# A change to a kernel

A Trainium2 kernel in raw Bass. Each change is traced through the code before it is run; then its result is given, and at the end why.

## The inputs

From the reference program:

~~~python
kernel_name = 'mk_gnn_preln_d1_gnn_r32_4359fb'
_drawn_inputs = setup_inputs
def setup_inputs(seed: int=0):
    np.random.seed(seed)
    _w = jnp.asarray
    def _rec_inputs():
        import jax
        import jax.numpy as jnp
        _gk = jax.random.key(seed)
        x = -0.0003713 + 1 * jax.random.normal(jax.random.fold_in(_gk, 1), (3125, 128), jnp.float32)
        _s = jax.random.randint(jax.random.fold_in(_gk, 2), (25000,), 0, 3125, jnp.int32)
        _d = jax.random.randint(jax.random.fold_in(_gk, 3), (25000,), 0, 3125, jnp.int32)
        _loop = jnp.arange(3125, dtype=jnp.int32)
        src = jnp.concatenate([_s, _d, _loop])
        dst = jnp.concatenate([_d, _s, _loop])
        _o = jnp.argsort(dst, stable=True)
        src = src[_o]
        dst = dst[_o]
        edge_attr_32 = 0.000312547 + 1.00004 * jax.random.normal(jax.random.fold_in(_gk, 11), (53125, 32), jnp.float32)
        return (x, src, dst, edge_attr_32)
    x, src, dst, edge_attr_32 = _rec_inputs()
    def _L0_gnn_setup():
        import jax, jax.numpy as jnp
        import numpy as np
        N = 3125
        E = 15625
        C_IN = 128
        C_OUT = 128
        C_EDGE = 32
        MESSAGE_STEPS = 2
        def _xavier(key, fan_in, fan_out):
            limit = float(np.sqrt(6.0 / (fan_in + fan_out)))
            return jax.random.uniform(key, (fan_in, fan_out), jnp.float32, -limit, limit)
        key = jax.random.key(seed)
        k = jax.random.split(key, 6)
        x = jax.random.normal(k[0], (N, C_IN), jnp.float32)
        edge_index = jax.random.randint(k[1], (2, E), 0, N, jnp.int64)
        edge_attr = jax.random.normal(k[2], (E, C_EDGE), jnp.float32)
        We1 = _xavier(k[3], 2 * C_IN + C_EDGE, C_OUT)
        be1 = jnp.zeros((C_OUT,), jnp.float32)
        We2 = _xavier(k[4], C_OUT, C_OUT)
        be2 = jnp.zeros((C_OUT,), jnp.float32)
        bias = jnp.zeros((C_OUT,), jnp.float32)
        return {'x': x, 'edge_index': edge_index, 'edge_attr': edge_attr, 'We1': We1, 'be1': be1, 'We2': We2, 'be2': be2, 'bias': bias}
    _L0_gnn_all = _L0_gnn_setup()
    _L0_gnn_in = {k: v for k, v in _L0_gnn_all.items() if k in ('We1', 'be1', 'We2', 'be2', 'bias')}
    del _L0_gnn_all
    return {'x': x, 'src': src, 'dst': dst, 'edge_attr_32': edge_attr_32, 'L0_gnn_We1': _L0_gnn_in['We1'], 'L0_gnn_be1': _L0_gnn_in['be1'], 'L0_gnn_We2': _L0_gnn_in['We2'], 'L0_gnn_be2': _L0_gnn_in['be2'], 'L0_gnn_bias': _L0_gnn_in['bias']}
def setup_inputs(seed=0):
    import zlib
    import numpy as np
    out = dict(_drawn_inputs(seed))
    spreads = {'L0_gnn_be1': (0.0, 0.1), 'L0_gnn_be2': (0.0, 0.1), 'L0_gnn_bias': (0.0, 0.1)}
    factors = {}
    for name, (base, spread) in spreads.items():
        noise = np.random.default_rng([zlib.crc32(name.encode()), seed]).standard_normal(out[name].shape)
        drawn = base * np.exp(spread * noise) if base else spread * noise
        out[name] = jnp.asarray(drawn.astype(out[name].dtype))
    for name, factor in factors.items():
        out[name] = (out[name] * factor).astype(out[name].dtype)
    return out
~~~

## The kernel

This version passes the check below. Parts that the changes do not touch are left out, as marked.

~~~python
import concourse.bass as bass
from concourse import mybir
from contextlib import ExitStack
N = 3125
E = 53125
C = 128
CE = 32
STEPS = 2
P = 128
NODE_TILES = -(-N // P)
NP = NODE_TILES * P
TILES = 4
EDGE_GROUP = TILES * P
GROUPS = -(-E // EDGE_GROUP)
EP = GROUPS * EDGE_GROUP
WINDOW = 64
U = 4
ITERS = GROUPS // U
LAG = 3
BY_PE = [1, 1]
PE_GROUP = 2
PARTS = 3
MB = 2
BATCH = 4
BATCHES = [(b, min(BATCH, NODE_TILES - b)) for b in range(0, NODE_TILES, BATCH)]
K_PRE = WINDOW + CE + 1
CHUNK = NP // 8
EPS = 1e-5
LOOP_TILES = ITERS - LAG
TAIL_TILES = NODE_TILES - LOOP_TILES
TURNS = LOOP_TILES + 1
assert GROUPS % U == 0 and NP % 8 == 0 and CHUNK <= 512 and TAIL_TILES == 2 and N + WINDOW <= NP
def gnn_kernel(nc, x, src_groups, dst_groups, dst_row, src_row, group_base, edge_t, we1, be1, we2, be2, bias, p_tab, q_tab, out):
    fp32, bf16, i32, i16 = mybir.dt.float32, mybir.dt.bfloat16, mybir.dt.int32, mybir.dt.int16
    ALU = mybir.AluOpType
    ACT = mybir.ActivationFunctionType
    AX = mybir.AxisListType
# ... lines 38 to 41 left out
    with ctx:
        def sb(name, shape, dt=fp32):
            return ctx.enter_context(nc.sbuf_tensor(name, shape, dt))
        def sem(name):
            return ctx.enter_context(nc.semaphore(name))
# ... lines 47 to 59 left out
        tile_out = sb("tile_out", [P, TAIL_TILES, 2, C])
# ... lines 61 to 73 left out
        lhs = sb("lhs", [K_PRE, U, EDGE_GROUP])
# ... lines 75 to 77 left out
        gath = sb("gath", [P, U, TILES, C])
        act_in = sb("act_in", [P, U, TILES, C])
        onehot = sb("onehot", [P, U, TILES, WINDOW])
        node_ids = sb("node_ids", [P, NODE_TILES, P], i16)
        src_rows = sb("src_rows", [P, max(BY_PE) * P], i32)
        src_rows16 = sb("src_rows16", [P, max(BY_PE) * P], i16)
        src_onehot = sb("src_onehot", [P, max(BY_PE), NODE_TILES, P], bf16)
        p_parts = [sb(f"p_parts{s}", [P, NODE_TILES, PARTS, C], bf16) for s in range(STEPS)]
        rest = [sb(f"rest{k}", [P, BATCH, C]) for k in range(2)]
        dst_f = sb("dst_f", [P, TILES])
        onehot_all = norm[:, :, :].rearrange("p t c -> p (t c)")
        bank = [ctx.enter_context(nc.psum_tensor(f"bank{b}", [P, 512], fp32)) for b in range(8)]
# ... lines 90 to 117 left out
        window_in = [sem(f"window_in{u}") for u in range(U)]
        idx_in = [sem(f"idx_in{u}") for u in range(U)]
        groups_started = sem("groups_started")
        gath_zero = sem("gath_zero")
        ids_ready = sem("ids_ready")
        srcrow_in = sem("srcrow_in")
        src16_ready = sem("src16_ready")
        src_onehot_ready = sem("src_onehot_ready")
        first_parts = sem("first_parts")
        parts_ready = sem("parts_ready")
        gathered = [sem(f"gathered{u}") for u in range(U)]
        picks_built = sem("picks_built")
# ... lines 130 to 132 left out
        relu_done = sem("relu_done")
# ... lines 134 to 145 left out
        updated = sem("updated")
# ... lines 147 to 149 left out
        tile_staged = sem("tile_staged")
        stored = sem("stored")
        marker = sb("marker", [1, 1])
        TABLE_DMAS = [len(BATCHES)] + [TURNS] * (STEPS - 1)
        W_DMAS, T_DMAS = 4 + 2 * U, 2
        block = ctx.enter_context(nc.Block())
        by_dma = [[TILES - (BY_PE[s] if u == PE_GROUP else 0) for u in range(U)] for s in range(STEPS)]
        def rows_before(s, i, u):
            return sum(by_dma[r][u] for r in range(s)) * ITERS + by_dma[s][u] * i
        def outside_flag(eng):
            eng.wait_ge(outside_ready, 1)
            return eng.value_load(outside[0:1, 0:1], min_val=0, max_val=1)
        @block.sync
        def _(sp):
            def load_x(b, t0, n):
                sp.dma_start(x_sb[:, t0:t0 + n, :], x_v[:, t0:t0 + n, :]).then_inc(x_in[b], 16)
            load_x(0, *BATCHES[0])
            sp.dma_start(dst_pt[:, :, :], dst_groups).then_inc(tables_in, 16)
            sp.dma_start(base_all[:, :], group_base.to_broadcast([P, GROUPS])).then_inc(tables_in, 16)
            for b in range(1, len(BATCHES)):
                load_x(b, *BATCHES[b])
            sp.dma_start(w1sd[:, :, :], we1[0:2 * C, :].rearrange("(k p) c -> p k c", k=2)).then_inc(weights_in, 16)
            for u in range(U):
                sp.dma_start(rhs[WINDOW:WINDOW + CE, u, :], we1[2 * C:2 * C + CE, :]).then_inc(weights_in, 16)
                sp.dma_start(rhs[WINDOW + CE:K_PRE, u, :], be1).then_inc(weights_in, 16)
            sp.dma_start(w2[:, :], we2).then_inc(weights_in, 16)
# ... lines 176 to 193 left out
            def load_src_row(s, i, first):
                if not first:
                    sp.wait_ge(src16_ready, s * ITERS + i)
                n = BY_PE[s] * P
                end = (PE_GROUP + 1) * EDGE_GROUP
                sp.dma_start(src_rows[:, 0:n], src_row[bass.ds(i, 1), end - n:end].to_broadcast([P, n])
                             ).then_inc(srcrow_in, 16)
            def load_window(s, i, u):
                base = sp.value_load(base_all[0:1, bass.ds(i * U + u, 1)], min_val=0, max_val=N)
                sp.dma_start(rhs[0:WINDOW, u, :], q_tab[s][bass.ds(base, WINDOW), :]).then_inc(window_in[u], 16)
            def general_group(s, g):
                seq = s * GROUPS + g
                sp.wait_ge(gen_group_done, seq + 1)
                sp.dma_start(src_idx[:, 0, :], src_groups[:, bass.ds(g, 1), :].rearrange("p g j -> p (g j)")
                             ).then_inc(gen_in, 16)
                sp.dma_start(src_idx[:, 1, :], dst_groups[:, bass.ds(g, 1), :].rearrange("p g j -> p (g j)")
                             ).then_inc(gen_in, 16)
                sp.dma_start(lhs[WINDOW:WINDOW + CE, 0, :], edge_t[:, bass.ds(g * EDGE_GROUP, EDGE_GROUP)]
                             ).then_inc(gen_in, 16)
# ... lines 213 to 233 left out
        def _(pool):
            nc.gpsimd.memset(ident[:, :], 0.0).then_inc(ident_zero, 1)
            pool.wait_ge(ident_zero, 1)
            nc.gpsimd.affine_select(out=ident[:, :], in_=ident[:, :], compare_op=ALU.not_equal, fill=1.0, base=0,
                                    pattern=[[-1, P]], channel_multiplier=1).then_inc(ident_ready, 1)
            nc.gpsimd.iota(iota_part[:, :], pattern=[[0, 1]], base=0, channel_multiplier=1,
                           allow_small_or_imprecise_dtypes=True)
            nc.gpsimd.iota(iota_nodes[:, 0:WINDOW], pattern=[[1, WINDOW]], base=0, channel_multiplier=0,
                           allow_small_or_imprecise_dtypes=True)
            nc.gpsimd.memset(eps[:, :], EPS)
            nc.gpsimd.memset(ones[:, :], 1.0).then_inc(consts_ready, 1)
            pool.wait_ge(consts_ready, 1)
            nc.gpsimd.iota(first_node[:, :, :].rearrange("p (i u) j -> p i (u j)", u=U), pattern=[[P, ITERS], [0, U * TILES]],
                           base=-(LAG - 1) * P, channel_multiplier=0, allow_small_or_imprecise_dtypes=True).then_inc(ids_ready, 1)
            pool.wait_ge(ids_ready, 1)
            nc.gpsimd.memset(lhs[WINDOW + CE:K_PRE, :, :], 1.0).then_inc(bias_ready, 1)
            pool.wait_ge(bias_ready, 1)
            nc.gpsimd.memset(gath[:, PE_GROUP, TILES - max(BY_PE):TILES, :], 0.0).then_inc(gath_zero, 1)
            nc.gpsimd.iota(node_ids[:, :, :], pattern=[[P, NODE_TILES], [0, P]], base=0, channel_multiplier=1,
                           allow_small_or_imprecise_dtypes=True).then_inc(ids_ready, 1)
            for s in range(STEPS):
                nc.gpsimd.memset(msgT[s][:, :], 0.0).then_inc(msg_zero, 1)
            def windowed_group(s, i, u, first):
                if not first:
                    pool.wait_ge(sum_done, s * GROUPS + i * U + u - U + 1)
                pool.wait_ge(idx_in[u], 16 * (s * ITERS + i + 1))
                pool.sem_inc(groups_started, 1)
                for j in range(by_dma[s][u]):
                    nc.gpsimd.indirect_dma_start(gath[:, u, j, :], None, p_tab[s],
                                                 bass.IndirectOffsetOnAxis(ap=src_idx[:, u, j:j + 1], axis=0)
                                                 ).then_inc(gathered[u], 16)
            def general_group(s, g):
                seq = s * GROUPS + g
                pool.wait_ge(gen_in, 48 * (seq + 1))
                pool.sem_inc(groups_started, 1)
                for k, tab in enumerate((p_tab[s], q_tab[s])):
                    for j in range(TILES):
                        nc.gpsimd.indirect_dma_start(gath[:, k, j, :], None, tab,
                                                     bass.IndirectOffsetOnAxis(ap=src_idx[:, k, j:j + 1], axis=0)
                                                     ).then_inc(gen_gathered, 16)
            flag = outside_flag(pool)
            pool.wait_ge(gath_zero, 1)
            for s in range(STEPS):
                pool.wait_ge(p_stored[s], 16 * TABLE_DMAS[s])
                with pool.If(flag == 0):
                    for u in range(U):
                        windowed_group(s, 0, u, s == 0)
                    with pool.Fori(1, ITERS) as i:
                        for u in range(U):
                            windowed_group(s, i, u, False)
                with pool.Else():
                    pool.wait_ge(q_stored[s], 16 * TABLE_DMAS[s])
                    if s == 0:
                        nc.gpsimd.iota(iota_nodes[:, :], pattern=[[1, NP]], base=0, channel_multiplier=0,
                                       allow_small_or_imprecise_dtypes=True).then_inc(all_nodes_ready, 1)
                    with pool.Fori(0, GROUPS) as g:
                        general_group(s, g)
        @block.scalar
        def _(act):
            def stage_table(b, t0, n, banks, prod, staged, to):
                act.wait_ge(prod, b + 1)
                nc.scalar.activation(to[:, t0:t0 + n, :],
                                     bank[banks + b % 2][:, 0:n * C].rearrange("p (t c) -> p t c", c=C), ACT.Copy
                                     ).then_inc(staged, 1)
            def store_q(b, t0, n):
                act.wait_ge(q_staged, b + 1)
                act.dma_start(q_v[0][:, t0:t0 + n, :], norm[:, t0:t0 + n, :]).then_inc(q_stored[0], 16)
            def part_first(t0, n):
                nc.scalar.activation(p_parts[0][:, t0:t0 + n, 0, :], stage[:, t0:t0 + n, :], ACT.Copy
                                     ).then_inc(first_parts, 1)
            def root(b, t0, n):
                act.wait_ge(stats_done, b + 1)
                nc.scalar.activation(rstd[:, t0:t0 + n, :], mv[:, t0:t0 + n, 1:2], ACT.Sqrt, bias=eps[:, :]
                                     ).then_inc(std_done, 1)
# ... lines 308 to 328 left out
            store_q(len(BATCHES) - 1, *BATCHES[-1])
            nc.scalar.activation(deg_one[:, :], iota_part[0:2, :].to_broadcast([2, NP]), ACT.Copy).then_inc(deg_ready, 1)
            def relu_group(s, i, u):
                act.wait_ge(sum_done, s * GROUPS + i * U + u + 1)
                nc.scalar.activation(act_in[:, u, :, :], act_in[:, u, :, :], ACT.Relu).then_inc(relu_done, 1)
            def send_tiles(s, t, first, n=1, split=False):
# ... lines 335 to 337 left out
                if s < STEPS - 1:
                    if not first:
                        act.wait_ge(p_stored[s + 1], 16 * t)
                        act.wait_ge(q_stored[s + 1], 16 * t)
                        if split:
                            act.wait_ge(parts_ready, len(BATCHES) + t)
                    nc.scalar.activation(tile_out[:, 0:n, :, :], bank[7][:, 0:n * 2 * C].rearrange(
                        "p (t k c) -> p t k c", t=n, k=2), ACT.Copy).then_inc(tile_staged, 1)
                    act.wait_ge(tile_staged, seq + 1)
                    for k, (tab, is_stored) in enumerate(((p_tab, p_stored), (q_tab, q_stored))):
                        act.dma_start(tab[s + 1][rows, :].rearrange("(t p) c -> p t c", t=n), tile_out[:, 0:n, k, :]
# ... lines 349 to 352 left out
                else:
                    if not first:
                        act.wait_ge(stored, 16 * t)
                    nc.scalar.activation(tile_out[:, 0:n, 0, :], bank[7][:, 0:n * C].rearrange(
                        "p (t c) -> p t c", t=n), ACT.Copy).then_inc(tile_staged, 1)
                    act.wait_ge(tile_staged, seq + 1)
                    act.dma_start(out[rows, :].rearrange("(t p) c -> p t c", t=n), tile_out[:, 0:n, 0, :]
                                  ).then_inc(stored, 16)
            def narrow_src_row(s, i, first):
                turn = s * ITERS + i
                act.wait_ge(srcrow_in, 16 * (turn + 1))
                if not first:
                    act.wait_ge(src_onehot_ready, turn)
                n = BY_PE[s] * P
                nc.scalar.activation(src_rows16[:, 0:n], src_rows[:, 0:n], ACT.Copy).then_inc(src16_ready, 1)
            def windowed_iteration(s, i, tile, first_tile=False, last=False):
                for u in range(U):
                    if u == U - 1 and tile:
                        send_tiles(s, i - LAG, first_tile, split=True)
                    if u == PE_GROUP and not last:
                        narrow_src_row(s, i + 1, False)
                    if u == PE_GROUP and last and s < STEPS - 1:
                        narrow_src_row(s + 1, 0, False)
                    relu_group(s, i, u)
# ... lines 377 to 398 left out
        def _(pe):
            pe.wait_ge(ident_ready, 1)
            pe.wait_ge(consts_ready, 1)
            def project(which, b, t0, n, prod, staged):
                if b >= 2:
                    pe.wait_ge(staged, b - 1)
                for j in range(n):
                    t = t0 + j
                    last = nc.tensor.matmul(bank[2 * which + b % 2][:, j * C:(j + 1) * C],
                                            hT[:, t * P:(t + 1) * P], w1sd[:, which, :], start=True, stop=True)
                last.then_inc(prod, 1)
            def transpose(b, t0, n):
                pe.wait_ge(norm_done, b + 1)
                if b >= 2:
                    pe.wait_ge(hT0_done, b - 1)
                for j in range(n):
                    last = nc.tensor.transpose(bank[4 + b % 2][:, j * P:(j + 1) * P], norm[:, t0 + j, :], ident[:, :])
                last.then_inc(transposed, 1)
            for b, (t0, n) in enumerate(BATCHES):
# ... lines 418 to 420 left out
                if b >= 1:
                    pe.wait_ge(hT0_done, b)
                    project(0, b - 1, *BATCHES[b - 1], p_prod, p_staged)
            pe.wait_ge(hT0_done, len(BATCHES))
            project(0, len(BATCHES) - 1, *BATCHES[-1], p_prod, p_staged)
            pe.wait_ge(extremes_ready, 1)
# ... lines 427 to 430 left out
            def pre_activation(s, i, u, first):
                done = s * GROUPS + i * U + u
                pe.wait_ge(window_in[u], 32 * (s * ITERS + i + 1))
                pe.wait_ge(picks_built, done + 1)
                if not first:
                    pe.wait_ge(sum_done, done - U + 1)
                for j in range(by_dma[s][u]):
                    last = nc.tensor.matmul(bank[u][:, j * C:(j + 1) * C], lhs[:, u, j * P:(j + 1) * P], rhs[:, u, :],
                                            start=True, stop=True)
                if u == PE_GROUP:
                    pe.wait_ge(src_onehot_ready, s * ITERS + i + 1)
                    for m in range(BY_PE[s]):
                        j = TILES - BY_PE[s] + m
                        o = bank[u][:, j * C:(j + 1) * C]
                        nc.tensor.matmul(o, lhs[:, u, j * P:(j + 1) * P], rhs[:, u, :], start=True, stop=False)
                        for t in range(NODE_TILES):
                            for part in range(PARTS):
                                last = nc.tensor.matmul(o, src_onehot[:, m, t, :], p_parts[s][:, t, part, :], start=False,
                                                        stop=(t, part) == (NODE_TILES - 1, PARTS - 1))
                last.then_inc(pre_done, 1)
            def sum_messages(s, seq, u, first):
                pe.wait_ge(sum_onehot_built, seq + 1)
                pe.wait_ge(relu_done, seq + 1)
                if not first:
                    pe.wait_ge(msgs_added, seq - MB + 1)
                m = bank[4 + u % MB]
                for j in range(TILES):
                    last = nc.tensor.matmul(m[:, 0:WINDOW], act_in[:, u, j, :], onehot[:, u, j, :],
                                            start=(j == 0), stop=(j == TILES - 1))
                if s == 0:
                    for j in range(TILES):
                        half = onehot[:, u, j, :].bitcast(bf16).rearrange("p (n two) -> p n two", two=2)[:, :, 1]
                        last = nc.tensor.matmul(m[0:1, WINDOW:2 * WINDOW],
                                                ones[:, :].bitcast(bf16)[:, 1:2], half,
                                                start=(j == 0), stop=(j == TILES - 1))
                last.then_inc(msgs_summed, 1)
            def update_tiles(s, t, first, n=1):
                nodes = bass.ds(t * P, n * P)
                if not first:
                    pe.wait_ge(updated, s * TURNS + t)
                rows = 1 if s < STEPS - 1 else 2
                nc.tensor.matmul(bank[6][:, 0:n * P], w2[:, :], msgT[s][:, nodes], start=True, stop=False)
                nc.tensor.matmul(bank[6][:, 0:n * P], tail_rows[0:rows, :], deg_one[0:rows, nodes],
                                 start=False, stop=True).then_inc(update_prod, 1)
            def finish_tiles(s, t, first, n=1):
                seq = s * TURNS + t
                pe.wait_ge(updated, seq + 1)
                if not first:
                    pe.wait_ge(tile_staged, seq)
                for j in range(n):
                    h = h_tile[:, j * P:(j + 1) * P]
                    if s < STEPS - 1:
                        last = nc.tensor.matmul(bank[7][:, j * 2 * C:(j + 1) * 2 * C], h,
                                                w1sd[:, :, :].rearrange("p k c -> p (k c)"), start=True, stop=True)
                    else:
                        o = bank[7][:, j * C:(j + 1) * C]
                        nc.tensor.matmul(o, h, ident[:, :], start=True, stop=False)
                        last = nc.tensor.matmul(o, ident[:, :],
                                                x_sb[:, bass.ds(t + j, 1), :].rearrange("p t c -> p (t c)"),
                                                start=False, stop=True)
                last.then_inc(tile_prod, 1)
            def windowed_iteration(s, i, first, tile, first_tile=False):
                for u in range(U):
                    if u == U - 1 and tile:
                        pe.wait_ge(msgs_added, s * GROUPS + i * U)
                        update_tiles(s, i - LAG, first_tile and s == 0)
                    if first and u == PE_GROUP:
                        pe.wait_ge(parts_ready, len(BATCHES) + s * TURNS)
                    pre_activation(s, i, u, first and s == 0)
                    if u >= 2 or not first:
                        seq = s * GROUPS + i * U + u - 2
                        sum_messages(s, seq, (u - 2) % U, first and s == 0 and u - 2 < MB)
                if tile:
                    finish_tiles(s, i - LAG, first_tile and s == 0)
            def general_group(s, g):
                seq = s * GROUPS + g
                pe.wait_ge(gen_in, 48 * (seq + 1))
                for j in range(TILES):
                    last = nc.tensor.matmul(bank[0][:, j * C:(j + 1) * C],
                                            lhs[WINDOW:K_PRE, 0, j * P:(j + 1) * P],
                                            rhs[WINDOW:K_PRE, 0, :], start=True, stop=True)
                last.then_inc(gen_pre, 1)
                per_group = TILES * (2 if s == 0 else 1)
                sums_before = g * per_group + (0 if s == 0 else 2 * TILES * GROUPS)
                for j in range(TILES):
                    pe.wait_ge(gen_onehot, seq * TILES + j + 1)
                    for k in range(8):
                        last = nc.tensor.matmul(bank[k][:, 0:CHUNK], act_in[:, 0, j, :],
                                                onehot_all[:, k * CHUNK:(k + 1) * CHUNK], start=True, stop=True)
                    last.then_inc(gen_summed, 1)
                    if s == 0:
                        pe.wait_ge(gen_added, sums_before + 2 * j + 1)
                        for k in range(8):
                            last = nc.tensor.matmul(bank[k][0:1, 0:CHUNK], ones[:, :],
                                                    onehot_all[:, k * CHUNK:(k + 1) * CHUNK], start=True, stop=True)
                        last.then_inc(gen_summed, 1)
            flag = outside_flag(pe)
            pe.wait_ge(bias_ready, 1)
            pe.wait_ge(p_staged, len(BATCHES))
            pe.wait_ge(q_staged, len(BATCHES))
            for s in range(STEPS):
                with pe.If(flag == 0):
                    windowed_iteration(s, 0, True, False)
                    with pe.Fori(1, LAG) as i:
                        windowed_iteration(s, i, False, False)
                    windowed_iteration(s, LAG, False, True, True)
# ... lines 537 to 541 left out
                with pe.Else():
                    with pe.Fori(0, GROUPS) as g:
                        general_group(s, g)
                    pe.wait_ge(step_done, s + 1)
                    update_tiles(s, 0, s == 0)
                    finish_tiles(s, 0, s == 0)
                    with pe.Fori(1, LOOP_TILES) as t:
                        update_tiles(s, t, False)
                        finish_tiles(s, t, False)
                update_tiles(s, LOOP_TILES, False, TAIL_TILES)
                finish_tiles(s, LOOP_TILES, False, TAIL_TILES)
        @block.vector
        def _(dve):
            chain = [0]
            def link(ins):
                chain[0] += 1
                ins.then_inc(dve_chain, 1)
                dve.wait_ge(dve_chain, chain[0])
            def tile_stats(b, t0, n):
                dve.wait_ge(x_in[b], 16)
                for t in range(t0, t0 + n):
                    last = nc.vector.bn_stats(stats[:, t, :], x_sb[:, t, :])
                last.then_inc(stats_link, 1)
            def tile_variance(b, t0, n):
                dve.wait_ge(stats_link, b + 1)
                for t in range(t0, t0 + n):
                    last = nc.vector.bn_aggr(mv[:, t, :], stats[:, t, :])
                last.then_inc(stats_done, 1)
            def invert_std(b, t0, n):
                dve.wait_ge(std_done, b + 1)
                nc.vector.reciprocal(rstd[:, t0:t0 + n, :], rstd[:, t0:t0 + n, :]).then_inc(rstd_ready, 1)
            def normalize(b, t0, n):
                dve.wait_ge(stats_done, b + 1)
                dve.wait_ge(rstd_ready, b + 1)
                for t in range(t0, t0 + n):
                    last = nc.vector.tensor_scalar(norm[:, t, :], x_sb[:, t, :], mv[:, t, 0:1], rstd[:, t, :],
                                                   ALU.subtract, ALU.mult)
                last.then_inc(norm_done, 1)
# ... lines 580 to 606 left out
            dve.wait_ge(outside_sum, 1)
            nc.vector.tensor_scalar(outside[:, :], bank[7][0:1, 0:1], 1.0, None, ALU.min).then_inc(outside_ready, 1)
            def split(parts, src, seq):
                n = src.shape[1]
                r = [rest[k][:, 0:n, :] for k in range(2)]
                out = [parts[:, :, k, :] for k in range(PARTS)]
                nc.vector.tensor_tensor(r[0], src, out[0], ALU.subtract).then_inc(split_link, 1)
                dve.wait_ge(split_link, 2 * seq + 1)
                nc.vector.tensor_scalar(out[1], r[0], 1.0, None, ALU.mult).then_inc(split_link, 1)
                dve.wait_ge(split_link, 2 * seq + 2)
                nc.vector.tensor_tensor(out[2], r[0], out[1], ALU.subtract).then_inc(parts_ready, 1)
            def split_tiles(s, t, n=1):
                dve.wait_ge(first_parts, len(BATCHES) + t + 1)
                dve.wait_ge(parts_ready, len(BATCHES) + t)
                split(p_parts[s + 1][:, bass.ds(t, n), :, :], tile_out[:, 0:n, 0, :],
                      len(BATCHES) + t)
            def build_src_onehot(s, i, first):
                dve.wait_ge(src16_ready, s * ITERS + i + 1)
                for m in range(BY_PE[s]):
                    last = nc.vector.tensor_tensor(
                        src_onehot[:, m, :, :],
                        src_rows16[:, m * P:(m + 1) * P].unsqueeze(1).to_broadcast([P, NODE_TILES, P]),
                        node_ids[:, :, :], ALU.is_equal)
                last.then_inc(src_onehot_ready, 1)
            def build_picks(s, i, u, first):
                k = i * U + u
                done = s * GROUPS + k
                dve.wait_ge(dstrow_in[u], 16 * (s * ITERS + i + 1))
                if not first:
                    dve.wait_ge(pre_done, done - U + 1)
                nc.vector.tensor_scalar(lhs[0:WINDOW, u, :], dst_rows[:, u, :],
                                        window_node[:, bass.ds(k, 1)], None, ALU.is_equal).then_inc(picks_built, 1)
            def build_sum_onehot(s, i, u, first):
                k = i * U + u
                if not first:
                    dve.wait_ge(msgs_summed, s * GROUPS + k - U + 1)
                nc.vector.tensor_tensor(onehot[:, u, :, :],
                                        rel[:, bass.ds(k, 1), :].rearrange("p g j -> p (g j)").unsqueeze(2)
                                        .to_broadcast([P, TILES, WINDOW]),
                                        iota_nodes[:, 0:WINDOW].unsqueeze(1).to_broadcast([P, TILES, WINDOW]),
                                        ALU.is_equal).then_inc(sum_onehot_built, 1)
            def add_gathered(s, seq, it, u, first):
                dve.wait_ge(pre_done, seq + 1)
                dve.wait_ge(gathered[u], 16 * it)
                if not first:
                    dve.wait_ge(msgs_summed, seq - U + 2)
                nc.vector.tensor_tensor(act_in[:, u, :, :].rearrange("p j c -> p (j c)"), bank[u][:, :],
                                        gath[:, u, :, :].rearrange("p j c -> p (j c)"), ALU.add
                                        ).then_inc(sum_done, 1)
            def window_base(k):
                return dve.value_load(base_all[0:1, bass.ds(k, 1)], min_val=0, max_val=N)
            def add_messages(s, base, seq, u, first):
                dve.wait_ge(msgs_summed, seq + 1)
                if not first:
                    dve.wait_ge(msgs_added, seq)
                if s == 0:
                    nc.vector.tensor_tensor(deg_one[0:1, bass.ds(base, WINDOW)], deg_one[0:1, bass.ds(base, WINDOW)],
                                            bank[4 + u % MB][0:1, WINDOW:2 * WINDOW], ALU.add)
                nc.vector.tensor_tensor(msgT[s][:, bass.ds(base, WINDOW)], msgT[s][:, bass.ds(base, WINDOW)],
                                        bank[4 + u % MB][:, 0:WINDOW], ALU.add).then_inc(msgs_added, 1)
            def update_h(s, t, first, n=1):
                seq = s * TURNS + t
                nodes = bass.ds(t * P, n * P)
                h = h_tile[:, 0:n * P]
                dve.wait_ge(update_prod, seq + 1)
                if not first:
                    dve.wait_ge(tile_prod, seq)
                    dve.wait_ge(h_kept, seq if s == 0 else TURNS)
                nc.vector.tensor_tensor(h, hT[:, nodes], bank[6][:, 0:n * P], ALU.add).then_inc(updated, 1)
                if s < STEPS - 1:
                    dve.wait_ge(updated, seq + 1)
                    nc.vector.tensor_scalar(hT[:, nodes], h, 1.0, None, ALU.mult).then_inc(h_kept, 1)
            def windowed_iteration(s, i, first, tile, first_tile=False, last=False):
                for u in range(U):
                    if u < U - 1 or not last:
                        ahead = u + 1
                        build_picks(s, i + ahead // U, ahead % U, first and s == 0 and ahead < U)
                    build_sum_onehot(s, i, u, first and s == 0)
                    if u == U - 1 and tile and not first_tile and s < STEPS - 1:
                        split_tiles(s, i - LAG - 1)
                    if u >= 1 or not first:
                        seq = s * GROUPS + i * U + u - 1
                        it = rows_before(s, i + (u >= 1), (u - 1) % U)
                        add_gathered(s, seq, it, (u - 1) % U, first and s == 0)
                    if u >= 3 or not first:
                        k = i * U + u - 3
                        add_messages(s, window_base(k), s * GROUPS + k, (u - 3) % U, first and s == 0 and u == 3)
                    if u == PE_GROUP + 1 and not last:
                        build_src_onehot(s, i + 1, False)
                    if u == 1 and first and s > 0:
                        split_tiles(s - 1, LOOP_TILES, TAIL_TILES)
                if tile:
                    update_h(s, i - LAG, first_tile and s == 0)
            def general_group(s, g):
                seq = s * GROUPS + g
                dve.wait_ge(gen_pre, seq + 1)
                dve.wait_ge(gen_gathered, 2 * TILES * 16 * (seq + 1))
                nc.vector.tensor_copy(dst_f[:, :], src_idx[:, 1, :])
                a = act_in[:, 0, :, :].rearrange("p j c -> p (j c)")
                glink(nc.vector.tensor_tensor(a, bank[0][:, :], gath[:, 0, :, :].rearrange("p j c -> p (j c)"),
                                              ALU.add), s, g)
                glink(nc.vector.tensor_tensor(a, a, gath[:, 1, :, :].rearrange("p j c -> p (j c)"), ALU.add), s, g)
                glink(nc.vector.tensor_scalar(a, a, 0.0, None, ALU.max), s, g)
                per_group = TILES * (2 if s == 0 else 1)
                sums_before = g * per_group + (0 if s == 0 else 2 * TILES * GROUPS)
                for j in range(TILES):
                    nc.vector.tensor_scalar(onehot_all[:, :], iota_nodes[:, :], dst_f[:, j:j + 1], None,
                                            ALU.is_equal).then_inc(gen_onehot, 1)
                    n = j * (2 if s == 0 else 1)
                    dve.wait_ge(gen_summed, sums_before + n + 1)
                    for k in range(8):
                        m = msgT[s][:, k * CHUNK:(k + 1) * CHUNK]
                        last = nc.vector.tensor_tensor(m, m, bank[k][:, 0:CHUNK], ALU.add)
                    last.then_inc(gen_added, 1)
                    dve.wait_ge(gen_added, sums_before + n + 1)
                    if s == 0:
                        dve.wait_ge(gen_summed, sums_before + n + 2)
                        for k in range(8):
                            d = deg_one[0:1, k * CHUNK:(k + 1) * CHUNK]
                            last = nc.vector.tensor_tensor(d, d, bank[k][0:1, 0:CHUNK], ALU.add)
                        last.then_inc(gen_added, 1)
                        dve.wait_ge(gen_added, sums_before + n + 2)
                nc.vector.memset(marker[:, :], 0.0).then_inc(gen_group_done, 1)
            links = [0]
            def glink(ins, s, g):
                ins.then_inc(gen_link, 1)
                links[0] = links[0] % 3 + 1
                dve.wait_ge(gen_link, 3 * (s * GROUPS + g) + links[0])
            def split_first(batches):
                for b in batches:
                    t0, n = BATCHES[b]
                    dve.wait_ge(first_parts, b + 1)
                    if b >= 1:
                        dve.wait_ge(parts_ready, b)
                    split(p_parts[0][:, t0:t0 + n, :, :], stage[:, t0:t0 + n, :], b)
            flag = outside_flag(dve)
            dve.wait_ge(msg_zero, STEPS)
            for s in range(STEPS):
                with dve.If(flag == 0):
                    if s == 0:
                        dve.wait_ge(gath_zero, 1)
                        split_first(range(0, 3))
                    build_picks(s, 0, 0, s == 0)
                    if s == 0:
                        dve.wait_ge(ids_ready, 2)
                        split_first(range(3, len(BATCHES)))
                        dve.wait_ge(deg_ready, 1)
                    build_src_onehot(s, 0, s == 0)
                    windowed_iteration(s, 0, True, False)
                    with dve.Fori(1, LAG) as i:
                        windowed_iteration(s, i, False, False)
# ... lines 758 to 781 left out
def kernel(x, src, dst, edge_attr_32, L0_gnn_We1, L0_gnn_be1, L0_gnn_We2, L0_gnn_be2, L0_gnn_bias):
# ... lines 783 to 785 left out
    def padded(a, rows, fill=0):
        a = np.asarray(a)
        return np.concatenate([a, np.full((rows - a.shape[0], *a.shape[1:]), fill, a.dtype)])
# ... lines 789 to 803 left out
    args = {k: nc.dram_tensor(k, a.shape, mybir.dt.from_np(a.dtype), kind="ExternalInput").ap()
            for k, a in arrays.items()}
    tables = {k: [nc.dram_tensor(f"{k}{s}", (NP, C), mybir.dt.float32, kind="Internal").ap() for s in range(STEPS)]
              for k in ("p_tab", "q_tab")}
    out = nc.dram_tensor("out", (NP, C), mybir.dt.float32, kind="ExternalOutput").ap()
# ... lines 809 to 811 left out
~~~

## The check

Each version is built for the chip and then run in the instruction-level simulator with its race detector on. The run must end, and the outputs must be finite and agree with the reference within bounds. A version can fail by a data race, a semaphore race, a deadlock, NaN or inf, wrong values, a read of memory that it has not written, or a refusal by the build. The simulator fills memory that was never written with NaN and refuses most reads of bytes that still belong to an earlier tile.

## Change 1, to the kernel above

~~~diff
--- before.py
+++ after.py
@@ -17,7 +17,6 @@
 U = 4
 ITERS = GROUPS // U
 LAG = 3
-BY_PE = [1, 1]
 PE_GROUP = 2
 PARTS = 3
 MB = 2
@@ -79,9 +78,9 @@
         act_in = sb("act_in", [P, U, TILES, C])
         onehot = sb("onehot", [P, U, TILES, WINDOW])
         node_ids = sb("node_ids", [P, NODE_TILES, P], i16)
-        src_rows = sb("src_rows", [P, max(BY_PE) * P], i32)
-        src_rows16 = sb("src_rows16", [P, max(BY_PE) * P], i16)
-        src_onehot = sb("src_onehot", [P, max(BY_PE), NODE_TILES, P], bf16)
+        src_rows = sb("src_rows", [P, P], i32)
+        src_rows16 = sb("src_rows16", [P, P], i16)
+        src_onehot = sb("src_onehot", [P, NODE_TILES, P], bf16)
         p_parts = [sb(f"p_parts{s}", [P, NODE_TILES, PARTS, C], bf16) for s in range(STEPS)]
         rest = [sb(f"rest{k}", [P, BATCH, C]) for k in range(2)]
         dst_f = sb("dst_f", [P, TILES])
@@ -118,11 +117,12 @@
         window_in = [sem(f"window_in{u}") for u in range(U)]
         idx_in = [sem(f"idx_in{u}") for u in range(U)]
         groups_started = sem("groups_started")
-        gath_zero = sem("gath_zero")
         ids_ready = sem("ids_ready")
         srcrow_in = sem("srcrow_in")
         src16_ready = sem("src16_ready")
         src_onehot_ready = sem("src_onehot_ready")
+        rows_fetched = sem("rows_fetched")
+        rows_joined = sem("rows_joined")
         first_parts = sem("first_parts")
         parts_ready = sem("parts_ready")
         gathered = [sem(f"gathered{u}") for u in range(U)]
@@ -153,9 +153,10 @@
         TABLE_DMAS = [len(BATCHES)] + [TURNS] * (STEPS - 1)
         W_DMAS, T_DMAS = 4 + 2 * U, 2
         block = ctx.enter_context(nc.Block())
-        by_dma = [[TILES - (BY_PE[s] if u == PE_GROUP else 0) for u in range(U)] for s in range(STEPS)]
+        by_dma = [TILES - (u == PE_GROUP) for u in range(U)]
+        fetched = bank[7][:, 0:PARTS * C]
         def rows_before(s, i, u):
-            return sum(by_dma[r][u] for r in range(s)) * ITERS + by_dma[s][u] * i
+            return by_dma[u] * (s * ITERS + i)
         def outside_flag(eng):
             eng.wait_ge(outside_ready, 1)
             return eng.value_load(outside[0:1, 0:1], min_val=0, max_val=1)
@@ -194,9 +195,8 @@
             def load_src_row(s, i, first):
                 if not first:
                     sp.wait_ge(src16_ready, s * ITERS + i)
-                n = BY_PE[s] * P
                 end = (PE_GROUP + 1) * EDGE_GROUP
-                sp.dma_start(src_rows[:, 0:n], src_row[bass.ds(i, 1), end - n:end].to_broadcast([P, n])
+                sp.dma_start(src_rows[:, :], src_row[bass.ds(i, 1), end - P:end].to_broadcast([P, P])
                              ).then_inc(srcrow_in, 16)
             def load_window(s, i, u):
                 base = sp.value_load(base_all[0:1, bass.ds(i * U + u, 1)], min_val=0, max_val=N)
@@ -248,7 +248,6 @@
             pool.wait_ge(ids_ready, 1)
             nc.gpsimd.memset(lhs[WINDOW + CE:K_PRE, :, :], 1.0).then_inc(bias_ready, 1)
             pool.wait_ge(bias_ready, 1)
-            nc.gpsimd.memset(gath[:, PE_GROUP, TILES - max(BY_PE):TILES, :], 0.0).then_inc(gath_zero, 1)
             nc.gpsimd.iota(node_ids[:, :, :], pattern=[[P, NODE_TILES], [0, P]], base=0, channel_multiplier=1,
                            allow_small_or_imprecise_dtypes=True).then_inc(ids_ready, 1)
             for s in range(STEPS):
@@ -258,7 +257,7 @@
                     pool.wait_ge(sum_done, s * GROUPS + i * U + u - U + 1)
                 pool.wait_ge(idx_in[u], 16 * (s * ITERS + i + 1))
                 pool.sem_inc(groups_started, 1)
-                for j in range(by_dma[s][u]):
+                for j in range(by_dma[u]):
                     nc.gpsimd.indirect_dma_start(gath[:, u, j, :], None, p_tab[s],
                                                  bass.IndirectOffsetOnAxis(ap=src_idx[:, u, j:j + 1], axis=0)
                                                  ).then_inc(gathered[u], 16)
@@ -272,7 +271,6 @@
                                                      bass.IndirectOffsetOnAxis(ap=src_idx[:, k, j:j + 1], axis=0)
                                                      ).then_inc(gen_gathered, 16)
             flag = outside_flag(pool)
-            pool.wait_ge(gath_zero, 1)
             for s in range(STEPS):
                 pool.wait_ge(p_stored[s], 16 * TABLE_DMAS[s])
                 with pool.If(flag == 0):
@@ -341,7 +339,7 @@
                         act.wait_ge(q_stored[s + 1], 16 * t)
                         if split:
                             act.wait_ge(parts_ready, len(BATCHES) + t)
-                    nc.scalar.activation(tile_out[:, 0:n, :, :], bank[7][:, 0:n * 2 * C].rearrange(
+                    nc.scalar.activation(tile_out[:, 0:n, :, :], bank[6][:, 0:n * 2 * C].rearrange(
                         "p (t k c) -> p t k c", t=n, k=2), ACT.Copy).then_inc(tile_staged, 1)
                     act.wait_ge(tile_staged, seq + 1)
                     for k, (tab, is_stored) in enumerate(((p_tab, p_stored), (q_tab, q_stored))):
@@ -353,7 +351,7 @@
                 else:
                     if not first:
                         act.wait_ge(stored, 16 * t)
-                    nc.scalar.activation(tile_out[:, 0:n, 0, :], bank[7][:, 0:n * C].rearrange(
+                    nc.scalar.activation(tile_out[:, 0:n, 0, :], bank[6][:, 0:n * C].rearrange(
                         "p (t c) -> p t c", t=n), ACT.Copy).then_inc(tile_staged, 1)
                     act.wait_ge(tile_staged, seq + 1)
                     act.dma_start(out[rows, :].rearrange("(t p) c -> p t c", t=n), tile_out[:, 0:n, 0, :]
@@ -363,8 +361,7 @@
                 act.wait_ge(srcrow_in, 16 * (turn + 1))
                 if not first:
                     act.wait_ge(src_onehot_ready, turn)
-                n = BY_PE[s] * P
-                nc.scalar.activation(src_rows16[:, 0:n], src_rows[:, 0:n], ACT.Copy).then_inc(src16_ready, 1)
+                nc.scalar.activation(src_rows16[:, :], src_rows[:, :], ACT.Copy).then_inc(src16_ready, 1)
             def windowed_iteration(s, i, tile, first_tile=False, last=False):
                 for u in range(U):
                     if u == U - 1 and tile:
@@ -434,20 +431,19 @@
                 pe.wait_ge(picks_built, done + 1)
                 if not first:
                     pe.wait_ge(sum_done, done - U + 1)
-                for j in range(by_dma[s][u]):
+                for j in range(TILES):
                     last = nc.tensor.matmul(bank[u][:, j * C:(j + 1) * C], lhs[:, u, j * P:(j + 1) * P], rhs[:, u, :],
                                             start=True, stop=True)
-                if u == PE_GROUP:
-                    pe.wait_ge(src_onehot_ready, s * ITERS + i + 1)
-                    for m in range(BY_PE[s]):
-                        j = TILES - BY_PE[s] + m
-                        o = bank[u][:, j * C:(j + 1) * C]
-                        nc.tensor.matmul(o, lhs[:, u, j * P:(j + 1) * P], rhs[:, u, :], start=True, stop=False)
-                        for t in range(NODE_TILES):
-                            for part in range(PARTS):
-                                last = nc.tensor.matmul(o, src_onehot[:, m, t, :], p_parts[s][:, t, part, :], start=False,
-                                                        stop=(t, part) == (NODE_TILES - 1, PARTS - 1))
                 last.then_inc(pre_done, 1)
+            def fetch_rows(s, i, first):
+                pe.wait_ge(src_onehot_ready, s * ITERS + i + 1)
+                if not first:
+                    pe.wait_ge(rows_joined, s * ITERS + i)
+                for t in range(NODE_TILES):
+                    last = nc.tensor.matmul(fetched, src_onehot[:, t, :],
+                                            p_parts[s][:, t, :, :].rearrange("p k c -> p (k c)"),
+                                            start=(t == 0), stop=(t == NODE_TILES - 1))
+                last.then_inc(rows_fetched, 1)
             def sum_messages(s, seq, u, first):
                 pe.wait_ge(sum_onehot_built, seq + 1)
                 pe.wait_ge(relu_done, seq + 1)
@@ -467,23 +463,21 @@
             def update_tiles(s, t, first, n=1):
                 nodes = bass.ds(t * P, n * P)
                 if not first:
-                    pe.wait_ge(updated, s * TURNS + t)
+                    pe.wait_ge(tile_staged, s * TURNS + t)
                 rows = 1 if s < STEPS - 1 else 2
                 nc.tensor.matmul(bank[6][:, 0:n * P], w2[:, :], msgT[s][:, nodes], start=True, stop=False)
                 nc.tensor.matmul(bank[6][:, 0:n * P], tail_rows[0:rows, :], deg_one[0:rows, nodes],
                                  start=False, stop=True).then_inc(update_prod, 1)
-            def finish_tiles(s, t, first, n=1):
+            def finish_tiles(s, t, n=1):
                 seq = s * TURNS + t
                 pe.wait_ge(updated, seq + 1)
-                if not first:
-                    pe.wait_ge(tile_staged, seq)
                 for j in range(n):
                     h = h_tile[:, j * P:(j + 1) * P]
                     if s < STEPS - 1:
-                        last = nc.tensor.matmul(bank[7][:, j * 2 * C:(j + 1) * 2 * C], h,
+                        last = nc.tensor.matmul(bank[6][:, j * 2 * C:(j + 1) * 2 * C], h,
                                                 w1sd[:, :, :].rearrange("p k c -> p (k c)"), start=True, stop=True)
                     else:
-                        o = bank[7][:, j * C:(j + 1) * C]
+                        o = bank[6][:, j * C:(j + 1) * C]
                         nc.tensor.matmul(o, h, ident[:, :], start=True, stop=False)
                         last = nc.tensor.matmul(o, ident[:, :],
                                                 x_sb[:, bass.ds(t + j, 1), :].rearrange("p t c -> p (t c)"),
@@ -494,14 +488,16 @@
                     if u == U - 1 and tile:
                         pe.wait_ge(msgs_added, s * GROUPS + i * U)
                         update_tiles(s, i - LAG, first_tile and s == 0)
-                    if first and u == PE_GROUP:
-                        pe.wait_ge(parts_ready, len(BATCHES) + s * TURNS)
                     pre_activation(s, i, u, first and s == 0)
+                    if u == PE_GROUP and not (first and s > 0):
+                        if first:
+                            pe.wait_ge(parts_ready, len(BATCHES))
+                        fetch_rows(s, i, first)
                     if u >= 2 or not first:
                         seq = s * GROUPS + i * U + u - 2
                         sum_messages(s, seq, (u - 2) % U, first and s == 0 and u - 2 < MB)
                 if tile:
-                    finish_tiles(s, i - LAG, first_tile and s == 0)
+                    finish_tiles(s, i - LAG)
             def general_group(s, g):
                 seq = s * GROUPS + g
                 pe.wait_ge(gen_in, 48 * (seq + 1))
@@ -530,6 +526,9 @@
             pe.wait_ge(q_staged, len(BATCHES))
             for s in range(STEPS):
                 with pe.If(flag == 0):
+                    if s > 0:
+                        pe.wait_ge(parts_ready, len(BATCHES) + s * TURNS)
+                        fetch_rows(s, 0, False)
                     windowed_iteration(s, 0, True, False)
                     with pe.Fori(1, LAG) as i:
                         windowed_iteration(s, i, False, False)
@@ -544,12 +543,12 @@
                         general_group(s, g)
                     pe.wait_ge(step_done, s + 1)
                     update_tiles(s, 0, s == 0)
-                    finish_tiles(s, 0, s == 0)
+                    finish_tiles(s, 0)
                     with pe.Fori(1, LOOP_TILES) as t:
                         update_tiles(s, t, False)
-                        finish_tiles(s, t, False)
+                        finish_tiles(s, t)
                 update_tiles(s, LOOP_TILES, False, TAIL_TILES)
-                finish_tiles(s, LOOP_TILES, False, TAIL_TILES)
+                finish_tiles(s, LOOP_TILES, TAIL_TILES)
         @block.vector
         def _(dve):
             chain = [0]
@@ -620,14 +619,16 @@
                 dve.wait_ge(parts_ready, len(BATCHES) + t)
                 split(p_parts[s + 1][:, bass.ds(t, n), :, :], tile_out[:, 0:n, 0, :],
                       len(BATCHES) + t)
-            def build_src_onehot(s, i, first):
+            def build_src_onehot(s, i):
                 dve.wait_ge(src16_ready, s * ITERS + i + 1)
-                for m in range(BY_PE[s]):
-                    last = nc.vector.tensor_tensor(
-                        src_onehot[:, m, :, :],
-                        src_rows16[:, m * P:(m + 1) * P].unsqueeze(1).to_broadcast([P, NODE_TILES, P]),
-                        node_ids[:, :, :], ALU.is_equal)
-                last.then_inc(src_onehot_ready, 1)
+                nc.vector.tensor_tensor(src_onehot[:, :, :],
+                                        src_rows16[:, :].unsqueeze(1).to_broadcast([P, NODE_TILES, P]),
+                                        node_ids[:, :, :], ALU.is_equal).then_inc(src_onehot_ready, 1)
+            def join_rows(s, i):
+                dve.wait_ge(rows_fetched, s * ITERS + i + 1)
+                nc.vector.tensor_reduce(gath[:, PE_GROUP, TILES - 1, :], fetched.rearrange("p (k c) -> p c k", k=PARTS),
+                                        AX.X, ALU.add).then_inc(rows_joined, 1)
+                dve.wait_ge(rows_joined, s * ITERS + i + 1)
             def build_picks(s, i, u, first):
                 k = i * U + u
                 done = s * GROUPS + k
@@ -687,14 +688,14 @@
                     if u >= 1 or not first:
                         seq = s * GROUPS + i * U + u - 1
                         it = rows_before(s, i + (u >= 1), (u - 1) % U)
+                        if u - 1 == PE_GROUP:
+                            join_rows(s, i)
                         add_gathered(s, seq, it, (u - 1) % U, first and s == 0)
                     if u >= 3 or not first:
                         k = i * U + u - 3
                         add_messages(s, window_base(k), s * GROUPS + k, (u - 3) % U, first and s == 0 and u == 3)
                     if u == PE_GROUP + 1 and not last:
-                        build_src_onehot(s, i + 1, False)
-                    if u == 1 and first and s > 0:
-                        split_tiles(s - 1, LOOP_TILES, TAIL_TILES)
+                        build_src_onehot(s, i + 1)
                 if tile:
                     update_h(s, i - LAG, first_tile and s == 0)
             def general_group(s, g):
@@ -744,14 +745,15 @@
             for s in range(STEPS):
                 with dve.If(flag == 0):
                     if s == 0:
-                        dve.wait_ge(gath_zero, 1)
                         split_first(range(0, 3))
                     build_picks(s, 0, 0, s == 0)
                     if s == 0:
                         dve.wait_ge(ids_ready, 2)
                         split_first(range(3, len(BATCHES)))
                         dve.wait_ge(deg_ready, 1)
-                    build_src_onehot(s, 0, s == 0)
+                    build_src_onehot(s, 0)
+                    if s > 0:
+                        split_tiles(s - 1, LOOP_TILES, TAIL_TILES)
                     windowed_iteration(s, 0, True, False)
                     with dve.Fori(1, LAG) as i:
                         windowed_iteration(s, i, False, False)
~~~

### Trace

1. Hunks in order.
- `BY_PE` is removed; `src_rows`, `src_rows16` become [P, P] and `src_onehot` becomes [P, 25, P].
- `gath_zero` is removed; `rows_fetched` and `rows_joined` are new.
- `by_dma` = [4, 4, 3, 4]; `fetched = bank[7][:, 0:384]`; `rows_before` is rewritten.
- `load_src_row`, `narrow_src_row`: same ranges, n = P.
- Pool: the memset of `gath[:, 2, 3, :]` and its wait go.
- `send_tiles` reads `bank[6]` instead of `bank[7]`.
- `pre_activation` runs four plain matmuls; `fetch_rows` is new (25 matmuls into bank 7).
- `update_tiles` waits on `tile_staged` instead of `updated`; `finish_tiles` writes bank 6 and loses its `tile_staged` wait.
- PE: `fetch_rows` follows `pre_activation` at u = 2; for s > 0, i = 0 it moves before the iteration.
- DVE: `join_rows` is new (bank 7 to `gath[:, 2, 3, :]`); the tail `split_tiles` moves before the iteration; the `gath_zero` wait goes.

2. Constants. NODE_TILES = 25, GROUPS = 104, ITERS = 26, LOOP_TILES = 23, TURNS = 24, len(BATCHES) = 7. `rows_before`: old value for u = 2 is 3·26·s + 3i, new is 3(26s + i). Equal.

3. Operands. `fetched` is 384 fp32 columns, 1536 bytes, inside one 2 KiB bank. Both matmul operands are bf16 in SBUF; `p_parts[s][:, t, :, :]` is contiguous over (k c). `start=(t == 0)` opens one group, and nothing else writes bank 7 inside the loop now. `tensor_reduce` has one PSUM input and an SBUF output; the three parts add to the value the old 75 matmuls formed. The tail in bank 6 uses 2·2·128 = 512 columns. All legal.

4. Bank 7 writers and readers. Does the first `fetch_rows` collide with the read for `outside`? PE passes `outside_flag`, which waits `outside_ready` ≥ 1, incremented by that read. Closed. Trip n = 26s + i: `join_rows` waits `rows_fetched` ≥ n+1; the next `fetch_rows` waits `rows_joined` ≥ n+1. For (1, 0) the wait is 26, met by `join_rows(0, 25)`. For (0, 0) `first` is True and the wait is skipped. Writes and reads of bank 7 alternate.

5. `gath[:, 2, 3, :]`. `join_rows` writes it at u = 3 and waits on its own `rows_joined` before `add_gathered` reads it, so the removed memset is not needed; the windowed gathers cover j = 0..2 only. The next overwrite follows `add_gathered(n, 2)`, which increments `sum_done` to seq+1; PE waits `sum_done` ≥ done−U+1 in `pre_activation(i+1, 2)` before `fetch_rows(i+1)`, whose increment gates the next `join_rows`. Ordered. For (1, 0) the fetch is earlier; DVE's join there follows its waits on `pre_done` for groups of step 1, and `msgs_summed` chains through `relu_done` and `sum_done`. Closed by that chain.

6. Bank 6. `update_tiles(seq)` waits `tile_staged` ≥ seq: ACT has copied tile seq−1 out. `update_h` reads after `update_prod` ≥ seq+1. `finish_tiles` overwrites after `updated` ≥ seq+1. ACT's wait before its copy lies in the left-out lines of `send_tiles`. The dropped `updated` ≥ seq is implied, since tile seq−1 was finished only after it.

7. Can the new `tile_staged` wait deadlock? PE at (i, u = 3) needs tile i−4 staged. PE finishes tile i−3 at the end of iteration i. The printed ACT code calls `send_tiles(s, i - LAG)` at u = 3 of its iteration i, before `relu_group(i, 3)`. It needs PE's end of iteration i, which needs relu only up to (i, 1). So tile i−4 is staged in ACT's iteration i−1. ACT's `parts_ready` ≥ 7+t wait is met by `split_tiles(s, i-LAG-1)` at DVE (i, 3), before `join_rows`; that needs only `first_parts` from the previous send. No cycle here. DVE at (i, 3) waits `rows_fetched`; PE at (i, 2) needs `src_onehot_ready` ≥ n+1, built in DVE's iteration i−1. No cycle.

8. Step boundary. PE waits `parts_ready` ≥ 7+24 = 31 before `fetch_rows(1, 0)`. DVE: `build_picks(1,0,0)` needs `pre_done` ≥ 101, met in step 0; `build_src_onehot(1, 0)` needs `src16_ready` ≥ 27, issued in ACT's last iteration; the tail split needs `first_parts` ≥ 31 and `parts_ready` ≥ 30. None needs PE in step 1. The count 30 is the passing code's own wait.

9. `src_onehot`: who orders the overwrite after PE's reads? `build_src_onehot` waits only on `src16_ready`. Before the change, `add_gathered` for group (i, 2) waited `pre_done` ≥ seq+1, and that increment sat on the last one-hot matmul. Now `pre_done` fires before `fetch_rows`. In its place `join_rows(s, i)` waits `rows_fetched` ≥ n+1 at u = 3, and `build_src_onehot(s, i + 1)` comes later in the same u = 3 pass. At i = 0 and i = 12 that holds; at i = 25 `last` skips the build, and `build_src_onehot(1, 0)` comes after `join_rows(0, 25)`. The increment is on the last matmul; the Trainium skill, "TensorE: Matmul & The Clock Gate", states that matmuls complete in program order. Closed.

10. `p_parts[1]` and `rest`. `fetch_rows(1, 0)` reads all 25 tiles after `parts_ready` ≥ 31. `p_parts[0]` is read after ≥ 7. The moved split keeps both its waits; `src16`'s overwrite keeps `src_onehot_ready` ≥ turn. ACT's next write of `tile_out` is (1, t = 0), with `first` possibly skipping waits; it follows PE's finish in iteration 3, which follows PE's wait on 31. Ordered.

11. Waits removed with the memset. Was `gath_zero` ordering anything else? DVE's `dve.wait_ge(gath_zero, 1)` preceded `build_picks`, and implied `bias_ready`, `ids_ready` ≥ 1 and `consts_ready`. Just above stands `dve.wait_ge(msg_zero, STEPS)`, incremented by Pool memsets issued after Pool itself waited on `consts_ready`, `ids_ready` and `bias_ready`; the same knowledge arrives by that route. On Pool, `pool.wait_ge(bias_ready, 1)` still stands between the `lhs` memset and the second `ids_ready` increment, and `pool.wait_ge(ids_ready, 1)` separates the two increments. Pool's own removed wait protected only `gath`, which Pool no longer memsets.

12. `pre_activation` for u = 2. Tile j = 3 is now a closed group in bank 2 like the others. `add_gathered` reads bank 2 after `pre_done`; PE's `fetch_rows` writes bank 7. `lhs[0:WINDOW, 2]` is rebuilt after `pre_done`, which follows its last reader. Different banks, no collision.

13. General path. `update_tiles(s, t)` waits `tile_staged` ≥ 24s+t. The first `general_group(1, 0)` writes `bank[6][:, 0:400]` at j = 0 while the tail copy could be pending, as bank 7 was before; it waits `gen_onehot`, which follows `gen_gathered`, and Pool gathers only after `p_stored[1]` reaches 16·24, after the tail copy. Closed. Part of the prologue is left out.

14. Weighing. No fault appears in the printed lines; the left-out loop tails and call sites are not judged. The riskiest new access is DVE's overwrite of `src_onehot` against the reads in `fetch_rows`, closed by `dve.wait_ge(rows_fetched, s * ITERS + i + 1)`; next is the sharing of bank 6, closed by `pe.wait_ge(tile_staged, s * TURNS + t)` and the `updated` wait. The version is expected to pass.

Verdict before the run: it passes the check (chance of passing: 80 in 100).

### Result

The version passed the check.

## Why change 1 passed

A near version failed with a data race:

~~~text
PsumBankConflict: PSUM bank conflict (core 0): PE WRITE(bank5) and the earlier DVE READ(bank5) both use PSUM bank 5, partitions 0-31, and nothing orders them: the earlier instruction is DVE instruction #125 and engine PE is only synchronized with DVE instructions through #122.
Prior Instruction I-2931 : DVE TensorReduce wait:S[rows_fetched]>=1 out=[dt.float32@gath_set+1408:[[2048, 128], [1, 128]]] in=[dt.float32@bank5_set+128:[[512, 128], [1, 128], [128, 3]]] op=AluOpType.add axis=AxisListType.X  update:S[rows_joined]++1
[cut]
~~~

From that version to this one (the hunks that bear on the fault; 2 others are left out):

~~~diff
--- before.py
+++ after.py
@@ -155,5 +155,5 @@
         block = ctx.enter_context(nc.Block())
         by_dma = [TILES - (u == PE_GROUP) for u in range(U)]
-        fetched = bank[4 + MB - 1][:, 2 * WINDOW:2 * WINDOW + PARTS * C]
+        fetched = bank[7][:, 0:PARTS * C]
         def rows_before(s, i, u):
             return by_dma[u] * (s * ITERS + i)
@@ -340,5 +340,5 @@
                         if split:
                             act.wait_ge(parts_ready, len(BATCHES) + t)
-                    nc.scalar.activation(tile_out[:, 0:n, :, :], bank[7][:, 0:n * 2 * C].rearrange(
+                    nc.scalar.activation(tile_out[:, 0:n, :, :], bank[6][:, 0:n * 2 * C].rearrange(
                         "p (t k c) -> p t k c", t=n, k=2), ACT.Copy).then_inc(tile_staged, 1)
                     act.wait_ge(tile_staged, seq + 1)
@@ -352,5 +352,5 @@
                     if not first:
                         act.wait_ge(stored, 16 * t)
-                    nc.scalar.activation(tile_out[:, 0:n, 0, :], bank[7][:, 0:n * C].rearrange(
+                    nc.scalar.activation(tile_out[:, 0:n, 0, :], bank[6][:, 0:n * C].rearrange(
                         "p (t c) -> p t c", t=n), ACT.Copy).then_inc(tile_staged, 1)
                     act.wait_ge(tile_staged, seq + 1)
@@ -464,21 +464,19 @@
                 nodes = bass.ds(t * P, n * P)
                 if not first:
-                    pe.wait_ge(updated, s * TURNS + t)
+                    pe.wait_ge(tile_staged, s * TURNS + t)
                 rows = 1 if s < STEPS - 1 else 2
                 nc.tensor.matmul(bank[6][:, 0:n * P], w2[:, :], msgT[s][:, nodes], start=True, stop=False)
                 nc.tensor.matmul(bank[6][:, 0:n * P], tail_rows[0:rows, :], deg_one[0:rows, nodes],
                                  start=False, stop=True).then_inc(update_prod, 1)
-            def finish_tiles(s, t, first, n=1):
+            def finish_tiles(s, t, n=1):
                 seq = s * TURNS + t
                 pe.wait_ge(updated, seq + 1)
-                if not first:
-                    pe.wait_ge(tile_staged, seq)
                 for j in range(n):
                     h = h_tile[:, j * P:(j + 1) * P]
                     if s < STEPS - 1:
-                        last = nc.tensor.matmul(bank[7][:, j * 2 * C:(j + 1) * 2 * C], h,
+                        last = nc.tensor.matmul(bank[6][:, j * 2 * C:(j + 1) * 2 * C], h,
                                                 w1sd[:, :, :].rearrange("p k c -> p (k c)"), start=True, stop=True)
                     else:
-                        o = bank[7][:, j * C:(j + 1) * C]
+                        o = bank[6][:, j * C:(j + 1) * C]
                         nc.tensor.matmul(o, h, ident[:, :], start=True, stop=False)
                         last = nc.tensor.matmul(o, ident[:, :],
~~~

The most fragile choice is where `fetched` lives. The Trainium skill, "PSUM — Partial Sum Buffer", states that two engines on one bank and quadrant at once collide even on disjoint columns, so PSUM is guarded by bank, not by address.

The near version put `fetched` in `bank[4 + MB - 1]`, bank 5, columns 128 to 511. `sum_messages` also writes bank 5, columns 0 to 127, for odd `u`. The message names the read: the DVE `TensorReduce` waiting on `rows_fetched>=1`, which is `join_rows(0, 0)`. The PE write is cut from the message; it is likely `sum_messages` for seq 1, issued at u = 3. With `first` true it waits only for `sum_onehot_built` ≥ 2 and `relu_done` ≥ 2, which stem from DVE work before that join.

This version sets `fetched = bank[7][:, 0:PARTS * C]`. Inside the windowed loop `fetch_rows` is the one writer of bank 7, and `pe.wait_ge(rows_joined, s * ITERS + i)` orders it after the previous read. Bank 7 is free because `finish_tiles` and `send_tiles` moved to bank 6. There `pe.wait_ge(tile_staged, s * TURNS + t)` holds `update_tiles` behind ACT's copy, and `pe.wait_ge(updated, seq + 1)` holds `finish_tiles` behind DVE's read. The chip was not run.

The trace in hindsight. Steps 3, 4 and 6 decided it: bank 7 has one writer in the loop, paced by `rows_fetched` and `rows_joined`, and bank 6 is paced by `tile_staged` and `updated`. Step 14 ranked the `src_onehot` overwrite first; the near version shows that the bank of `fetched` was the live risk. Step 6 rested on ACT's left-out wait in `send_tiles`; steps 7 and 8 on the left-out increment of `first_parts` and loop tails; step 13 on the left-out increment of `p_stored` and prologue. The pass settles these for the branch that the simulator ran; whether the `Else` path of step 13 ran is not shown.

To carry over. When a change gives a new matmul result a place in PSUM, list every other writer and reader of that whole bank, not only of those columns, and find the wait or barrier that orders each against the new accesses that another engine makes on the same quadrant. If a bank is freed by merging two uses into another, check the waits in both directions there.
